# A change to a kernel

A Trainium2 kernel in raw Bass. Each change is traced through the code before it is run; then its result is given, and at the end why.

## The inputs

The reference program's inputs, by name, type and shape:

~~~text
x: float32 [3125, 128]
src: int32 [100000]
dst: int32 [100000]
edge_attr_64: float32 [100000, 64]
edge_type_16: int32 [100000]
L0_gnn_We1: float32 [320, 32]
L0_gnn_be1: float32 [32]
L0_gnn_We2: float32 [32, 128]
L0_gnn_be2: float32 [128]
L0_gnn_Wn1: float32 [256, 64]
L0_gnn_bn1: float32 [64]
L0_gnn_Wn2: float32 [64, 128]
L0_gnn_bn2: float32 [128]
L1_gnn_W: float32 [128, 128]
L1_gnn_a_src: float32 [4, 32]
L1_gnn_a_tgt: float32 [4, 32]
L2_gnn_W: float32 [128, 128]
L2_gnn_a_left: float32 [16, 8]
L2_gnn_a_right: float32 [16, 8]
L2_gnn_bias: float32 [128]
L3_gnn_bases: float32 [8, 128, 128]
L3_gnn_coefficients: float32 [16, 8]
L3_gnn_w_self: float32 [128, 128]
~~~

## The kernel

This version passes the check below. Parts that the changes do not touch are left out, as marked.

~~~python
import math
from contextlib import ExitStack
from itertools import chain
import concourse.bass as bass
from concourse import mybir
ALU = mybir.AluOpType
ACT = mybir.ActivationFunctionType
AX = mybir.AxisListType
F32 = mybir.dt.float32
I32 = mybir.dt.int32
BF16 = mybir.dt.bfloat16
SP, DVE, ACTE = mybir.EngineType.SP, mybir.EngineType.DVE, mybir.EngineType.Activation
F16 = mybir.dt.float16
P = 128
# ... lines 15 to 19 left out
D = 128
# ... lines 21 to 23 left out
TILES = 4
BLOCK = TILES * P
HALF_TILES = TILES // 2
HALF = HALF_TILES * P
N_HALVES = (N_EDGES + N_BINS * (HALF - 1)) // HALF
UNROLL = 16
GROUP = 8
WIDE = 2 * GROUP
# ... lines 32 to 34 left out
EDGE_D = 64
N_REL, N_BASES = 16, 8
HID1, HID2 = 32, 64
IN_D = EDGE_D + HID1
# ... lines 39 to 56 left out
    for _ in extra:
        pass
def pipeline(eng, stages, unroll=UNROLL):
# ... lines 60 to 67 left out
    with eng.Fori(head // unroll, N_BLOCKS // unroll) as i:
        for c in range(unroll):
            for lag, fn in stages:
                at = c - lag
                fn(i * unroll + at, i + at // unroll, at % unroll)
# ... lines 73 to 93 left out
    def sb(self, name, shape, dt=F32):
        return self.ctx.enter_context(self.nc.sbuf_tensor(f"{self.tag}_{name}", shape, dt))
# ... lines 96 to 104 left out
def constants(nc, g):
    with Core(nc, "con") as c:
# ... lines 107 to 109 left out
        def _(gp):
# ... lines 111 to 117 left out
            ch.do(gp.iota(g.iota[:], pattern=[[1, P]], base=1, channel_multiplier=0,
                          allow_small_or_imprecise_dtypes=True))
            ch.do(gp.iota(g.iota_blocks[:], pattern=[[1, N_HALVES]], base=0, channel_multiplier=0,
                          allow_small_or_imprecise_dtypes=True))
            ch.do(gp.iota(g.iota_p[:], pattern=[[0, 1]], base=0, channel_multiplier=1,
                          allow_small_or_imprecise_dtypes=True))
# ... lines 124 to 130 stand in the diff
        (g.be2[:], args["be2"].unsqueeze(1)),
        (g.w1[:], args["W1"]), (g.w2[:], args["W2"]),
        (g.a1[:, 0, :], args["a_src"].rearrange("h f -> (h f)").partition_broadcast(P)),
        (g.a1[:, 1, :], args["a_tgt"].rearrange("h f -> (h f)").partition_broadcast(P)),
        (g.a2[:, 0, :], args["a_left"].rearrange("c h -> (c h)").partition_broadcast(P)),
        (g.a2[:, 1, :], args["a_right"].rearrange("c h -> (c h)").partition_broadcast(P)),
# ... lines 137 to 139 left out
def first_weights(g, args):
    return [
        (g.w0[:, 0:HID1], args["We1"][0:D, :]), (g.w0[:, HID1:IN_D], args["Wn1"][0:D, :]),
        (g.w0[:, IN_D:P], args["We1"][D:2 * D, :]),
        (g.bias0[:, HID1:IN_D], args["bn1"].partition_broadcast(P)),
        (g.bias0[:, IN_D:P], args["be1"].partition_broadcast(P)),
# ... lines 146 to 149 left out
def bin_counts(v, sort, s_count, n):
    for a in range(N_BINS):
        if a >= len(sort.in_bin):
            v.wait_ge(s_count, n + a + 1 - len(sort.in_bin))
        v.tensor_scalar(sort.in_bin[a % len(sort.in_bin)], sort.bin_f[:], float(a), 0.0, ALU.is_equal, ALU.add,
                        accum_out=sort.counts[:, a:a + 1]).then_inc(s_count, 1)
        yield
def block_tables(v, ch, g, sort, turn, bins_i, bins_f, starts):
    s_row, s_col, s_past, s_tab = turn
    total = sort.p_total[:, 0:N_BINS]
    yield ch.do(v.tensor_single_scalar(sort.upto[:], total, float(HALF - 1), ALU.add))
    yield ch.do(v.tensor_copy(sort.blocks_i[:], sort.upto[:]))
    yield ch.do(v.tensor_single_scalar(sort.blocks_i[:], sort.blocks_i[:], HALF.bit_length() - 1,
# ... lines 163 to 165 left out
    ch.do(v.scalar_tensor_tensor(sort.step[:], sort.blocks[:], float(-HALF), total, ALU.mult, ALU.add))
# ... lines 167 to 181 left out
    yield v.scalar_tensor_tensor(starts[:], g.iota_blocks[:, 0:N_HALVES], float(HALF), sort.p_tab[:, 0:N_HALVES],
# ... lines 183 to 208 left out
        ins = v.tensor_single_scalar(p_i[:, bit:bit + 1], p_i[:, 0:1], bit, ALU.logical_shift_right)
# ... lines 210 to 222 left out
    for _ in range(SRC_AT - 4):
# ... lines 224 to 262 left out
def relation_weights(v, g, s_in, s_wall):
# ... lines 264 to 266 left out
    for r in range(0, N_REL, 4):
        wall = g.wall[:, r:r + 4, :]
        for b in range(N_BASES):
            ge(v, s_wall, n)
            v.tensor_tensor(g.part[:] if b else wall, g.bases[:, b, :].unsqueeze(1).broadcast_to(wide),
                            per_base[:, r:r + 4, b:b + 1].broadcast_to(wide), ALU.mult).then_inc(s_wall, 1)
            n += 1
            yield
            if b:
                v.wait_ge(s_wall, n)
                v.tensor_tensor(wall, wall, g.part[:], ALU.add).then_inc(s_wall, 1)
# ... lines 278 to 301 left out
        low, high, less, more = a[:, :, 0:step], a[:, :, size - 1:step - 1:-1], b[:, :, 0:step], b[:, :, step:size]
    else:
        a, b = (w.rearrange("p (n two s) -> p n two s", two=2, s=step) for w in (here, there))
        low, high, less, more = a[:, :, 0, :], a[:, :, 1, :], b[:, :, 0, :], b[:, :, 1, :]
# ... lines 306 to 377 left out
def positions(v, ch, sort, pos_i, s_mm, s_pick, s_pos):
# ... lines 379 to 383 left out
    for a in range(N_BINS):
        if a >= PICKS:
            v.wait_ge(s_pos, a - PICKS + 1)
        ch.do(v.tensor_single_scalar(sort.in_bin[0], sort.bin_f[:], float(a), ALU.is_equal))
        ch.do(v.tensor_tensor_scan(sort.rank[:], sort.in_bin[0], sort.in_bin[0], 0.0, ALU.add, ALU.max))
        ins = v.scalar_tensor_tensor(sort.pick[:, a % PICKS, :], sort.rank[:], sort.base[0:SORT_P, a:a + 1],
                                     sort.in_bin[0], ALU.add, ALU.mult)
# ... lines 391 to 402 left out
def as_blocks(rec_dram):
    return rec_dram.rearrange("(k p t) w -> p k (t w)", p=P, t=HALF_TILES)
def opening(nc, g, args, edges_dram, rec_d_dram):
    with Core(nc, "ord") as c:
# ... lines 407 to 411 left out
        sort.bin_f, hot = c.sb("bin_f", [SORT_P, SORT_J], BF16), c.sb("hot", [SORT_P, SORT_J])
# ... lines 413 to 430 left out
        ht, stage = c.sb("ht", [D, N_ROWS]), c.sb("stage", [P, N_BINS, HID1])
# ... lines 432 to 436 left out
        s_dst, s_src, s_next, s_z, s_v, s_cnt, s_mm, s_flag, s_recs, s_out, s_emp, s_em, s_done, s_sc, s_id, s_vu, \
            s_w0, s_upick, s_upos, s_node, s_back, s_aims, s_tidy, s_put, s_slot, s_mean, s_std, s_rstd, s_h, s_t, \
            s_tc, s_m, s_mc, s_row, s_count = (
                c.sem(n) for n in
                "dst src next z v cnt mm flag recs out emp em done sc id vu w0 upick upos node back aims tidy put "
# ... lines 442 to 448 left out
        def _(sp):
            first, loads = first_weights(g, args), weight_loads(g, args)
            sp.dma_start(dst_i[:], args["dst"].rearrange(by_edge, p=SORT_P)).then_inc(s_dst, 16)
# ... lines 452 to 457 left out
            sp.dma_start(next_i[0:SORT_P - 1, :],
                         args["dst"].rearrange(by_edge, p=SORT_P)[1:SORT_P, 0:1],
# ... lines 460 to 471 left out
            for n in (3, len(groups) - 1):
                bins = slice(0 if n == 3 else 16, groups[n][-1] + 1)
# ... lines 474 to 479 left out
            with sp.If(unsorted > 0):
                sp.wait_ge(s_emp, 2)
                sp.dma_start(as_blocks(rec_d_dram), g.rec_d[:].rearrange("p (k t) w -> p k (t w)", t=HALF_TILES)
                             ).then_inc(s_em, 16)
                sp.wait_ge(s_sc, 16 * SORT_J)
                for n in range(2):
                    blocks = slice(n * SORT_K * BLOCK, (n + 1) * SORT_K * BLOCK)
# ... lines 487 to 495 left out
        def _(act):
            act.wait_ge(s_dst, 16)
            act.copy(dst_f, dst_i[:]).then_inc(s_recs, 1)
            for n, bins in enumerate(chunks):
# ... lines 500 to 504 left out
                here = slice(bins[0], bins[-1] + 1)
# ... lines 506 to 516 left out
            for n in range(len(groups) + 1):
                if n < len(groups):
                    for a in groups[n]:
                        ins = act.activation(g.H[:, a, :], g.X[:, a, :], ACT.Relu, bias=g.std[:, a:a + 1],
# ... lines 521 to 524 left out
                    act.wait_ge(s_t, n)
                    act.copy(ht[:, bins[0] * P:(bins[-1] + 1) * P],
                             p_t[(n - 1) % 2][:, 0:len(bins) * P]).then_inc(s_tc, 1)
        @block.vector
        def _(v):
            ch = Chain(v, s_v)
            v.memset(next_i[:], N_NODES).then_inc(s_z, 1)
            v.memset(g.X[:, FULL, :], 0.0).then_inc(s_z, 1)
            v.memset(eps[:], EPS)
            v.tensor_copy(g.we1_row[EDGE_D:IN_D, :], g.ident[EDGE_D:IN_D, EDGE_D:IN_D]).then_inc(s_z, 1)
            v.wait_ge(s_dst, 16)
            bin_numbers(v, ch, sort, dst_i)
            for n, _ in enumerate(bin_counts(v, sort, s_count, 0)):
                if n == N_BINS - 6:
                    v.wait_ge(s_next, 16)
                    ch.do(v.tensor_copy(next_f[:], next_i[:]))
                    v.wait_ge(s_recs, 1)
                    v.tensor_tensor(hot[:, 0:SORT_J - 1], dst_f[:, 0:SORT_J - 1], dst_f[:, 1:SORT_J], ALU.is_gt)
                    ch.do(v.tensor_tensor(hot[:, SORT_J - 1:SORT_J], dst_f[:, SORT_J - 1:SORT_J], next_f[:], ALU.is_gt))
                    ch.do(v.tensor_reduce(down[:], hot[:], AX.X, ALU.max))
# ... lines 545 to 551 left out
            def keep_nodes(n):
                bins = groups[n]
                here, wide = slice(bins[0], bins[-1] + 1), [P, len(bins), IN_D]
                made = p_m[n % 3][:, 0:len(bins) * P].rearrange("p (a f) -> p a f", f=P)
                v.wait_ge(s_m, n + 1)
                v.tensor_copy(stage[:, here, :], made[:, :, 0:HID1])
                v.tensor_tensor(g.dst0[:, here, :], made[:, :, HID1:P],
                                g.bias0[:, HID1:P].unsqueeze(1).broadcast_to(wide), ALU.add).then_inc(s_mc, 1)
# ... lines 560 to 566 left out
            v.tensor_tensor(g.keep[:, 1:N_HALVES], bins_f[:, 1:N_HALVES], bins_f[:, 0:N_HALVES - 1], ALU.is_equal)
            v.tensor_scalar(g.node[:], bins_f[:], float(P), g.iota_p[:], ALU.mult, ALU.add)
            ch.do(v.tensor_single_scalar(sort.none[0:1, :], g.first[0:1, :], float(N_EDGES - HALF), ALU.min))
# ... lines 570 to 575 left out
            with v.If(unsorted > 0):
# ... lines 577 to 582 left out
                for n in range(2):
# ... lines 584 to 587 left out
                    by_node = sort_rows(v, s_u, slots_a.bitcast(F32), slots_b.bitcast(F32), HALF).bitcast(I32)
# ... lines 589 to 637 left out
        def _(gp):
            gp.iota(recs[:, :, 2], pattern=[[1, SORT_J]], base=0, channel_multiplier=SORT_J).then_inc(s_id, 1)
            gp.iota(recs[:, :, 3].bitcast(F32), pattern=[[1, SORT_J]], base=0, channel_multiplier=SORT_J,
                    allow_small_or_imprecise_dtypes=True).then_inc(s_id, 1)
            gp.memset(g.rec_d[:], 0).then_inc(s_emp, 1)
            gp.wait_ge(s_emp, 1)
            gp.memset(g.rec_d[:, :, 1:2].bitcast(F32), float(-2 * N_ROWS)).then_inc(s_emp, 1)
            gp.iota(g.words[:], pattern=[[1 << INDEX_BIT, WORDS]], base=0,
# ... lines 646 to 649 left out
            with gp.If(unsorted > 0):
                gp.wait_ge(s_done, 1)
                gp.wait_ge(s_em, 16)
                for j in range(SORT_J):
                    gp.indirect_dma_start(rec_d_dram, bass.IndirectOffsetOnAxis(pos_i[:, j:j + 1], axis=0),
                                          recs[:, j, :], None).then_inc(s_sc, 16)
                gp.iota(slot_no, pattern=[[1, BLOCK]], base=0, channel_multiplier=0).then_inc(s_slot, 1)
                gp.iota(row_base, pattern=[[0, 1]], base=0, channel_multiplier=BLOCK,
                        allow_small_or_imprecise_dtypes=True).then_inc(s_slot, 1)
                for n in range(2):
                    gp.wait_ge(s_tidy, n + 1)
                    for j in range(BLOCK):
                        gp.indirect_dma_start(tidy[:, j, :], None, rec_d_dram,
                                              bass.IndirectOffsetOnAxis(slots_a[:, j:j + 1], axis=0)).then_inc(s_put, 16)
TURNS_AT, SUMS_AT = 7, 10
def source_tables(v, ch, g, sort, turn, bins_f, first_s, s_cnt):
# ... lines 666 to 668 left out
    yield ch.do(v.tensor_single_scalar(sort.none[0:1, :], first_s[0:1, :], float(P * WORDS - HALF), ALU.min))
    yield ch.do(v.tensor_copy(g.start_s[:], sort.none[0:1, :]))
THREE = [range(a, min(a + 3, N_BINS)) for a in range(0, N_BINS, 3)]
def span(bins):
    return slice(bins[0], bins[-1] + 1)
# ... lines 674 to 742 left out
        mm = pe.transpose(p_t[n % len(p_t)][:, i * P:(i + 1) * P], g.H[:, a, :], g.ident[:])
# ... lines 744 to 748 left out
def attention_nodes(nc, g, layer, tables):
    heads = 4 if layer == 1 else 8
    f, wide = D // heads, D + 2 * heads
    with Core(nc, f"n{layer}") as c:
# ... lines 753 to 762 left out
        def _(v):
# ... lines 764 to 767 left out
            rows = g.a1 if layer == 1 else g.a2
# ... lines 769 to 823 left out
        def _(sp):
            if layer == 1:
                sp.wait_ge(s_one, 1)
            rows = tables.rearrange("(a n) f -> n a f", a=N_BINS)
            for n in range(2, len(THREE), 3):
                here = slice(THREE[n - 2][0], THREE[n][-1] + 1)
                sp.wait_ge(s_mc, n + 1)
                sp.dma_start(rows[:, here, :], whole[:, here, :]).then_inc(s_row, 16)
            sp.wait_ge(s_row, 48)
def relation_nodes(nc, g, tables):
    with Core(nc, "n3") as c:
# ... lines 835 to 850 left out
        def _(v):
# ... lines 852 to 861 left out
            for a in range(N_BINS):
                if a:
                    next(tables_s, None)
                for part in (0, 2, 4):
                    n = 5 * a + part
                    v.wait_ge(s_m, n + 1)
                    if part == 0:
                        v.tensor_tensor(g.X[:, a, :], g.X[:, a, :], p_m[n % banks][:, 0:D], ALU.add).then_inc(s_mc, 1)
                        continue
                    if part == 2 and a >= ring:
                        v.wait_ge(s_out[a % ring], 16 * (a // ring))
                    v.tensor_copy(stage[:, a % ring, (part - 1) * 512:part * 512], p_m[n % banks][:]).then_inc(s_mc, 1)
# ... lines 874 to 883 left out
        def _(act):
# ... lines 885 to 888 left out
            for a in range(N_BINS):
                for part in (1, 3):
                    n = 5 * a + part
                    act.wait_ge(s_m, n + 1)
                    if part == 1 and a >= ring:
                        act.wait_ge(s_out[a % ring], 16 * (a // ring))
                    act.copy(stage[:, a % ring, (part - 1) * 512:part * 512], p_m[n % banks][:]).then_inc(s_ma, 1)
# ... lines 896 to 903 left out
        def _(pe):
# ... lines 905 to 908 left out
            def out(a, part, w):
                n = 5 * a + part
# ... lines 911 to 932 left out
        def _(sp):
            rows = tables.rearrange("(a n r) f -> a n (r f)", a=N_BINS, n=P)
            for a in range(N_BINS):
                sp.wait_ge(s_mc, 3 * a + 3)
                sp.wait_ge(s_ma, 2 * a + 2)
                sp.dma_start(rows[a], stage[:, a % ring, :]).then_inc(s_out[a % ring], 16)
            for n in range(ring):
                sp.wait_ge(s_out[n], 16 * len(range(n, N_BINS, ring)))
def rec_f(rec, k):
    return rec[:, bass.ds(k * TILES, TILES), 1:2].bitcast(F32).broadcast_to([P, TILES, P])
# ... lines 943 to 947 left out
def halves_of(nc, engine, table, most):
    values = []
    def two(k, b):
        if b % AT_ONCE == 0:
            where = table[0:1, bass.ds(2 * k, 2 * AT_ONCE)]
# ... lines 953 to 957 left out
def tick(eng, sem):
    eng.sem_inc(sem, 1)
def gather_stages(act, gp, rec, words, index, rows, tables, s_ix, s_g, s_tick, s_free, ring=UNROLL):
    per = 16 * TILES * len(rows)
    def lay(k, q, b):
        ge(act, s_g[b], q * per)
        for n, w in enumerate(words):
            ins = act.copy(index[b][:, n, :], rec[:, bass.ds(k * TILES, TILES), w])
        ins.then_inc(s_ix, 1)
    def gather(k, q, b):
        ge(gp, s_free, k - (ring - 1))
        gp.wait_ge(s_ix, k + 1)
        tick(gp, s_tick)
        for n in range(len(rows)):
            for t in range(TILES):
                gp.indirect_dma_start(rows[n][b][:, t, :], None, tables[n],
                                      bass.IndirectOffsetOnAxis(index[b][:, n, t:t + 1], axis=0)).then_inc(s_g[b], 16)
    return lay, gather
def edge_mlp(nc, g, args, edge_attr, edges_dram, rec_d_dram):
    with Core(nc, "mlp") as c:
        hot = [c.sb(f"hot{b}", [P, TILES, P]) for b in range(RING)]
        index = [c.sb(f"index{b}", [P, 2, TILES], I32) for b in range(UNROLL)]
        row = [c.sb(f"row{b}", [P, TILES, IN_D]) for b in range(UNROLL)]
        aim = [c.sb(f"aim{b}", [P, BLOCK], I32) for b in range(UNROLL)]
# ... lines 982 to 988 stand in the diff
        less = c.sb("less", [P, D])
        own = [c.sb(f"own{b}", [P, TILES]) for b in range(2)]
        p_row, p_h1, p_h2, p_sum = (c.ps(n) for n in "row h1 h2 sum".split())
        p_em, p_nm = (c.ps(n, (P, 2 * BLOCK))[:].rearrange("p (h f) -> p h f", h=2)[:, :, 0:HALF]
                      for n in ("em", "nm"))
        s_g, s_tick = c.sems("g", UNROLL), c.sem("tick")
        (s_ix, s_init, s_hot, s_turn, s_turned, s_dst, s_h1, s_h1r, s_em, s_emr, s_h2, s_h2r, s_nm, s_nmr,
         s_sum, s_acc) = (c.sem(n) for n in
                          "ix init hot turn turned dst h1 h1r em emr h2 h2r nm nmr sum acc".split())
        s_e, s_r, s_aim = c.sems("e", UNROLL), c.sems("r", UNROLL), c.sems("aim", UNROLL)
        s_own, s_loc, s_hot_t, s_q, s_neg, s_ord, s_res, s_src = (
            c.sem(n) for n in "own loc hot_t q neg ord res src".split())
        g.source = [g.H[0:SORT_P].rearrange("p a f -> p (a f)")[:, n * SORT_J:(n + 1) * SORT_J].bitcast(I32) for n in range(4)]
        block = c.block()
        src_rows = [r[:, :, EDGE_D:IN_D] for r in row]
        io = (g.rec_d, (0, 2), index, (src_rows,), (g.tab0,), s_ix, s_g, s_tick, s_turn)
        @block.gpsimd
        def _(gp):
            gp.sem_inc(s_init, 1)
            unsorted = gp.value_load(g.unsorted[0:1, 0:1], min_val=0, max_val=1)
            def gather_edges(k, q, b):
                with gp.If(unsorted > 0):
                    for t in range(TILES):
                        gp.indirect_dma_start(row[b][:, t, 0:EDGE_D], None, edge_attr,
                                              bass.IndirectOffsetOnAxis(index[b][:, 1, t:t + 1], axis=0)
# ... lines 1014 to 1016 left out
        def _(sp):
            unsorted = sp.value_load(g.unsorted[0:1, 0:1], min_val=0, max_val=1)
            halves = halves_of(nc, SP, g.start, N_EDGES - HALF)
            def records_to(half):
                return g.rec_d[:, bass.ds(half * HALF_TILES, HALF_TILES), :].rearrange("p t w -> p (t w)")
            def load_run(k, q, b):
                ge(sp, s_turn, k - (UNROLL - 1))
                ge(sp, s_hot_t, k - (UNROLL - 1))
                tick(sp, s_tick)
                for h, start in halves(k, b):
                    edges, tiles = slice(h * HALF, (h + 1) * HALF), slice(h * HALF_TILES, (h + 1) * HALF_TILES)
                    sp.dma_start(records_to(2 * k + h),
                                 edges_dram[bass.ds(start, HALF), :].rearrange("(p t) w -> p (t w)", p=P)
                                 ).then_inc(s_r[b], 16)
                    sp.dma_start(aim[b][:, edges], args["dst"][bass.ds(start, HALF)].partition_broadcast(P)
                                 ).then_inc(s_aim[b], 16)
                    sp.dma_start(row[b][:, tiles, 0:EDGE_D],
                                 edge_attr[bass.ds(start, HALF), :].rearrange("(p t) f -> p t f", p=P)
                                 ).then_inc(s_e[b], 16 * HALF_TILES)
            def load_sorted(k, q, b):
                ge(sp, s_turn, k - (UNROLL - 1))
                ge(sp, s_hot_t, k - (UNROLL - 1))
                tick(sp, s_tick)
                for h in range(2):
                    edges = slice(h * HALF, (h + 1) * HALF)
                    sp.dma_start(records_to(2 * k + h), g.rec_b_dram[bass.ds((2 * k + h) * HALF, HALF), :].rearrange(
                        "(p t) w -> p (t w)", p=P)).then_inc(s_r[b], 16)
                    sp.dma_start(aim[b][:, edges], g.dst_d_dram[bass.ds((2 * k + h) * HALF, HALF)].partition_broadcast(P)
                                 ).then_inc(s_aim[b], 16)
            def load_source(k, q, b):
                if isinstance(k, int) and k == SRC_AT:
                    sp.wait_ge(s_res, 1)
                    for tile, key in zip(g.source, ("src", "dst", "type")):
# ... lines 1050 to 1054 left out
            tick(sp, s_tick)
        @block.scalar
        def _(act):
# ... lines 1058 to 1060 left out
                act.wait_ge(s_r[b], 32 * (q + 1))
                lay(k, q, b)
            def turned(k, q, b):
                act.wait_ge(s_turn, k + 1)
                ge(act, s_h1, k - 1)
                act.copy(row_t[b % 2][:], p_row[0:IN_D, :]).then_inc(s_turned, 1)
# ... lines 1067 to 1073 stand in the diff
                act.activation(em[b % 2][:].rearrange("p (h f) -> p h f", h=2), p_em, ACT.Relu,
                               bias=g.be2[:]).then_inc(s_emr, 1)
            def h2_relu(k, q, b):
                act.wait_ge(s_h2, k + 1)
                ge(act, s_nm, k - 1)
                act.activation(h2[b % 2][:], p_h2[:, 0:HALF], ACT.Relu).then_inc(s_h2r, 1)
            pipeline(act, [(0, lay_both), (3, turned), (5, h2_relu), (4, h1_relu), (4, em_relu)])
        @block.tensor
        def _(pe):
            pe.wait_ge(s_init, 2)
            def turn(k, q, b):
                ge(pe, s_turned, k)
                pe.wait_ge(s_e[b], 16 * TILES * (q + 1))
                pe.wait_ge(s_g[b], 16 * TILES * (q + 1))
                tick(pe, s_tick)
                for t in range(TILES):
                    mm = pe.transpose(p_row[0:IN_D, t * P:(t + 1) * P], row[b][:, t, :], g.ident[:])
# ... lines 1091 to 1104 stand in the diff
            def mm_h1(k, q, b):
# ... lines 1106 to 1131 stand in the diff
                ge(pe, s_nmr, k)
                pe.wait_ge(s_h2r, k + 1)
                tick(pe, s_tick)
                for t in range(2):
                    for n in range(2):
                        rows = slice(n * HID2, (n + 1) * HID2)
                        mm = pe.matmul(p_nm[:, n, t * P:(t + 1) * P], h2[b % 2][rows, t * P:(t + 1) * P],
                                       g.wn2[rows, :], start=True, stop=True)
                mm.then_inc(s_nm, 1)
            def mm_sum(k, q, b):
                ge(pe, s_acc, 2 * k)
                pe.wait_ge(s_hot, k + 1)
                pe.wait_ge(s_nmr, k + 1)
                for t in range(TILES):
                    mm = pe.matmul(half_sum(p_sum, t // HALF_TILES, D + 1), hot[b % RING][:, t, :], nm[b % 2][:, t, :],
                                   start=(t % HALF_TILES == 0), stop=(t % HALF_TILES == HALF_TILES - 1))
                mm.then_inc(s_sum, 1)
            pipeline(pe, [(1, turn), (3, mm_h2), (2, mm_h1), (4, mm_sum), (2, mm_em), (3, mm_nm), (2, mm_q)])
# ... lines 1150 to 1156 stand in the diff
            v.sem_inc(s_init, 1)
            v.wait_ge(s_init, 2)
            def localize(k, q, b):
                words = g.rec_d[:, bass.ds(k * TILES, TILES), :]
                target, edge = words[:, :, 1].bitcast(F32), words[:, :, 3].bitcast(F32)
                v.wait_ge(s_r[b], 32 * (q + 1))
                both = [P, 2, HALF_TILES]
                first, shift = (n[:, bass.ds(2 * k, 2)].unsqueeze(2).broadcast_to(both) for n in (g.first, g.shift))
# ... lines 1165 to 1170 left out
            def make_hot_t(k, q, b):
                v.wait_ge(s_aim[b], 32 * (q + 1))
                ge(v, s_q, k - (RING - 1))
                for h in range(2):
                    ins = aimed(v, g, hot_t[b % RING], aim[b], k, h)
                ins.then_inc(s_hot_t, 1)
# ... lines 1177 to 1184 stand in the diff
                tick(v, s_tick)
                for h, a in dst_bins(k, b):
                    ins = v.tensor_copy(dst[b % RING][:, h:h + 1, :], g.dst0[:, bass.ds(a, 1), :])
                ins.then_inc(s_dst, 1)
            def nm_relu(k, q, b):
                v.wait_ge(s_nm, k + 1)
                ge(v, s_sum, k - 1)
                v.tensor_tensor(nm[b % 2][:, :, 0:D].rearrange("p (h t) f -> p h t f", h=2),
                                p_nm.rearrange("p h (t f) -> p h t f", f=D),
                                less[:].unsqueeze(1).unsqueeze(1).broadcast_to([P, 2, TILES // 2, D]),
                                ALU.max).then_inc(s_nmr, 1)
            unrolled([(5, add_sum(nc, v, g, g.bin_d, p_sum, D + 1, 1, s_sum, s_acc, s_tick)), (4, nm_relu),
                      (0, localize), (0, make_hot_t), (0, bring_dst), (2, make_hot)],
                     source_words(v, g, s_ord, s_res, s_src), 4)
RING = 4
def half_sum(bank, h, width):
    return bank[:, h * HALF:h * HALF + width]
def aimed(v, g, hot_t, aim, k, h):
    edges = slice(h * HALF, (h + 1) * HALF)
    return v.tensor_scalar(hot_t[:, edges].rearrange("n (t p) -> n t p", p=P), aim[:, edges].rearrange(
        "n (p t) -> n t p", p=P), g.node[:, bass.ds(2 * k + h, 1)], None, ALU.is_equal)
def add_sum(nc, v, g, bin_of, p_sum, width, ring, s_sum, s_acc, s_tick):
    bins = halves_of(nc, DVE, bin_of, N_BINS - 1)
    def fn(k, q, b):
        bank = p_sum if ring == 1 else p_sum[b % ring]
        tick(v, s_tick)
        both = bins(k, b)
        v.wait_ge(s_sum, k + 1)
        for h, a in both:
            ge(v, s_acc, 2 * k + h)
            there = g.acc[:, bass.ds(a, 1), 0:width]
            v.tensor_tensor(there, there, half_sum(bank, h, width).unsqueeze(1), ALU.add).then_inc(s_acc, 1)
# ... lines 1217 to 1236 left out
def relation_sum(nc, g):
    with Core(nc, "rel") as c:
        hot = [c.sb(f"hot{b}", [P, TILES, P]) for b in range(UNROLL)]
# ... lines 1240 to 1243 left out
        row = [c.sb(f"row{b}", [P, TILES, D]) for b in range(UNROLL)]
        p_sum, p_iota = [c.ps(f"sum{b}") for b in range(2)], c.ps("iota")
        iota = p_iota[:, 0:P]
        s_g, s_word, s_tick = c.sems("g", UNROLL), c.sems("word", UNROLL), c.sem("tick")
        s_ix, s_hot, s_sum, s_acc, s_node, s_turn, s_loc, s_iota = (
            c.sem(n) for n in "ix hot sum acc node turn loc iota".split())
        block = c.block()
        io = (None, (0,), index, (row,), (g.tab3,), s_ix, s_g, s_tick, s_sum)
        @block.sync
        def _(sp):
            halves = halves_of(nc, SP, g.start_s, P * WORDS - HALF)
            def load(k, q, b):
                ge(sp, s_node, k - (UNROLL - 1))
                tick(sp, s_turn)
                for h, start in halves(k, b):
                    sp.dma_start(word[b][:, h * HALF_TILES:(h + 1) * HALF_TILES],
                                 g.words_dram[bass.ds(start, HALF)].rearrange("(p t) -> p t", p=P)
# ... lines 1261 to 1266 left out
        def _(pe):
            def mm_sum(k, q, b):
                ge(pe, s_acc, 2 * (k - 1))
                pe.wait_ge(s_hot, k + 1)
                pe.wait_ge(s_g[b], 16 * TILES * (q + 1))
                for t in range(TILES):
                    mm = pe.matmul(half_sum(p_sum[b % 2], t // HALF_TILES, D), hot[b][:, t, :], row[b][:, t, :],
                                   start=(t % HALF_TILES == 0), stop=(t % HALF_TILES == HALF_TILES - 1))
# ... lines 1275 to 1277 left out
        def _(v):
            v.tensor_copy(iota, g.iota[:]).then_inc(s_iota, 1)
            v.wait_ge(s_iota, 1)
            def decode(k, q, b):
# ... lines 1282 to 1285 left out
                ge(v, s_hot, k - 1)
                v.tensor_single_scalar(node_i[b % 2][:], word[b][:], KEY_BIT, ALU.logical_shift_right).then_inc(s_node, 1)
                v.wait_ge(s_node, k + 1)
                shift = g.shift_s[:, bass.ds(2 * k, 2)].unsqueeze(2).broadcast_to([P, 2, HALF_TILES])
                v.tensor_tensor(local[b % 2][:].rearrange("p (h t) -> p h t", h=2),
                                node_i[b % 2][:].rearrange("p (h t) -> p h t", h=2), shift, ALU.add).then_inc(s_loc, 1)
            def make_hot(k, q, b):
                ge(v, s_sum, k - (UNROLL - 1))
                v.wait_ge(s_loc, k + 1)
                v.tensor_tensor(hot[b][:], iota.unsqueeze(1).broadcast_to([P, TILES, P]),
                                local[b % 2][:].unsqueeze(2).broadcast_to([P, TILES, P]),
                                ALU.is_equal).then_inc(s_hot, 1)
            pipeline(v, [(0, decode), (0, make_hot), (UNROLL - 4, add_sum(nc, v, g, g.bin_s, p_sum, D, 2, s_sum, s_acc, s_tick))])
def softmax_sum(nc, g, args):
    H, f = 4, D // 4
    W = H * (f + 1)
    ROW = W + H
    LANES = GROUP * H
    cells = [P, GROUP, TILES, H]
    with Core(nc, "gat") as c:
        rows = c.sb("row", [P, WIDE, TILES, ROW])
        index = [c.sb(f"index{b}", [P, 1, TILES], I32) for b in range(WIDE)]
        aim = [c.sb(f"aim{b}", [P, BLOCK], I32) for b in range(RING)]
        hot_t = [c.sb(f"hot_t{b}", [P, BLOCK]) for b in range(RING)]
        hot = [c.sb(f"hot{b}", [P, TILES, P]) for b in range(4)]
# ... lines 1311 to 1316 left out
        same = lane[:, 5 * BLOCK:6 * BLOCK + 1]
        sums = c.sb("sums", [P, 2, 2 * GROUP, ROW])
# ... lines 1319 to 1327 left out
        s_g, s_aim, s_tick = c.sems("g", WIDE), c.sems("aim", RING), c.sem("tick")
        (s_ix, s_init, s_hot_t, s_tgt, s_t, s_low, s_fifth, s_e, s_loc, s_lane, s_laned, s_run, s_top, s_back, s_less,
         s_wgt, s_msg, s_hot, s_sum, s_kept, s_most, s_arg, s_fade, s_part, s_scaled, s_mul, s_acc, s_gap, s_shown) = (
            c.sem(n) for n in ("ix init hot_t tgt t low fifth e loc lane laned run top back less wgt msg hot sum kept "
                               "most arg fade part scaled mul acc gap shown").split())
# ... lines 1333 to 1350 left out
        def _(sp):
            unsorted = sp.value_load(g.unsorted[0:1, 0:1], min_val=0, max_val=1)
            halves = halves_of(nc, SP, g.start, N_EDGES - HALF)
            def aim_run(k, q, b):
                ge(sp, s_hot_t, k - (RING - 1))
                tick(sp, s_tick)
                for h, start in halves(k, b):
                    sp.dma_start(aim[b % RING][:, h * HALF:(h + 1) * HALF],
                                 args["dst"][bass.ds(start, HALF)].partition_broadcast(P)
                                 ).then_inc(s_aim[b % RING], 16)
            def aim_sorted(k, q, b):
                ge(sp, s_hot_t, k - (RING - 1))
                tick(sp, s_tick)
                sp.dma_start(aim[b % RING][:], g.dst_d_dram[bass.ds(k * BLOCK, BLOCK)].partition_broadcast(P)
                             ).then_inc(s_aim[b % RING], 32)
# ... lines 1366 to 1371 left out
        def _(act):
# ... lines 1373 to 1381 left out
            def bring_local(k, n, b, q):
# ... lines 1383 to 1385 left out
                act.copy(local[:, side(b)], here.unsqueeze(3).broadcast_to([P, TILES, GROUP, H])).then_inc(s_loc, 1)
# ... lines 1387 to 1407 left out
            def make_hot(k, q, b):
                act.wait_ge(s_gap, k + 1)
                ge(act, s_sum, k - 3)
                act.activation(hot[b % 4][:], gap[b % 2][:], ACT.Relu, scale=-1.0, bias=1.0).then_inc(s_hot, 1)
            def keep_sum(k, q, b):
                act.wait_ge(s_sum, k + 1)
                ge(act, s_acc, 2 * (k - (WIDE - 1)))
                at = b % GROUP * 2
                act.copy(sums[:, side(b), at:at + 2, :], p_sum[b % 2][:].rearrange("p (h w) -> p h w", h=2)[:, :, 0:ROW]).then_inc(s_kept, 1)
# ... lines 1417 to 1423 left out
        def _(pe):
            pe.wait_ge(s_init, 2)
            def take(k, q, b):
# ... lines 1427 to 1430 left out
                for t in range(TILES):
                    at = t * LANES + b % GROUP * H
# ... lines 1433 to 1445 left out
            def back(k, n, b, q):
                ge(pe, s_wgt, n)
                pe.wait_ge(s_top, n + 1)
                for side_at, lane_from in enumerate((lane_top, lane_mark)):
                    for t in range(TILES):
                        at = (side_at * TILES + t) * LANES
# ... lines 1452 to 1454 left out
            def mm_sum(k, q, b):
                ge(pe, s_kept, k - 1)
                pe.wait_ge(s_hot, k + 1)
# ... lines 1458 to 1464 left out
        def _(v):
# ... lines 1466 to 1471 left out
            def make_hot_t(k, q, b):
                v.wait_ge(s_aim[b % RING], 32 * (4 * q + b // RING + 1))
# ... lines 1474 to 1491 left out
            def tops(k, n, b, q):
# ... lines 1493 to 1495 left out
                v.tensor_tensor(joined[:, :, 1:HALF], far[:, :, 1:HALF], node[:, :, 0:HALF - 1],
                                ALU.is_equal).then_inc(s_run, 1)
# ... lines 1498 to 1510 left out
            def message(k, q, b):
                v.wait_ge(s_wgt, 2 * q + side(b) + 1)
                part = rows[:, b, :, 0:W].rearrange("p t (h f) -> p t h f", h=H)
# ... lines 1514 to 1531 left out
            def scale(k, n, b, q):
# ... lines 1533 to 1535 left out
                part = sums[:, side(b), :, 0:W].rearrange("p i (h f) -> p i h f", h=H)
                v.tensor_tensor(part, part, fade[:, side(b), 1].unsqueeze(3).broadcast_to([P, 2 * GROUP, H, f + 1]),
                                ALU.mult).then_inc(s_scaled, 1)
            bins = halves_of(nc, DVE, g.bin_d, N_BINS - 1)
            def add(k, q, b):
                tick(v, s_tick)
# ... lines 1542 to 1544 left out
                for h, a in both:
                    i, n = b % GROUP * 2 + h, 2 * k + h
                    ge(v, s_acc, n)
                    there = g.acc[:, bass.ds(a, 1), 0:W]
                    split = there.rearrange("p a (h f) -> p (a h) f", h=H)
                    v.tensor_tensor(kept.rearrange("p (h f) -> p h f", h=H), split,
                                    fade[:, side(b), 0, i].unsqueeze(2).broadcast_to([P, H, f + 1]),
                                    ALU.mult).then_inc(s_mul, 1)
                    v.wait_ge(s_mul, n + 1)
                    v.tensor_tensor(there, kept.unsqueeze(1), sums[:, side(b), i, 0:W].unsqueeze(1), ALU.add).then_inc(s_acc, 1)
# ... lines 1555 to 1557 left out
def attention_sum(nc, g, args):
    heads, f = 8, D // 8
    W, T = heads * (f + 1), heads
    with Core(nc, "att") as c:
        hot = [c.sb(f"hot{b}", [P, TILES, P]) for b in range(UNROLL)]
        index = [c.sb(f"index{b}", [P, 1, TILES], I32) for b in range(UNROLL)]
        row = [c.sb(f"row{b}", [P, TILES, heads, f + 1]) for b in range(UNROLL)]
        hot_t = [c.sb(f"hot_t{b}", [P, BLOCK]) for b in range(2)]
        tgt = [c.sb(f"tgt{b}", [P, 2, T]) for b in range(UNROLL)]
        val = [c.sb(f"val{b}", [P, TILES, heads]) for b in range(UNROLL)]
        p_hot = [c.ps(f"hot{b}") for b in range(2)]
        p_t = [c.ps(f"t{b}") for b in range(2)]
        p_sum = [c.ps(f"sum{b}") for b in range(2)]
        p_iota, p_wgt = c.ps("iota"), c.ps("wgt")
        iota, wgt = p_iota[:, 0:P], p_wgt[:, 0:TILES * heads].rearrange("p (t h) -> p t h", t=TILES)
        s_g, s_tick = c.sems("g", UNROLL), c.sem("tick")
        (s_ix, s_hot, s_turn, s_turned, s_tgt, s_t, s_read, s_val, s_wgt, s_msg, s_sum, s_acc) = (
            c.sem(n) for n in "ix hot turn turned tgt t read val wgt msg sum acc".split())
        s_mrg, s_out, s_swap, s_iota, s_in, s_wall = (c.sem(n) for n in "mrg out swap iota in wall".split())
        g.bases, g.coef = c.sb("bases", [D, N_BASES, D]), c.sb("coef", [P, N_REL * N_BASES])
        g.part = c.sb("part", [D, 4, D])
        block = c.block()
        flat = [r[:].rearrange("p t h f -> p t (h f)") for r in row]
        io = (g.rec_d, (0,), index, (flat,), (g.tab2,), s_ix, s_g, s_tick, s_sum)
# ... lines 1582 to 1591 left out
        def _(act):
            lay = gather_stages(act, None, *io)[0]
            bins = halves_of(nc, ACTE, g.bin_d, N_BINS - 1)
            def bring_tgt(k, q, b):
                ge(act, s_t, k - (UNROLL - 1))
                tick(act, s_tick)
                for h, a in bins(k, b):
                    ins = act.copy(tgt[b][:, h:h + 1, :], g.tgt[:, bass.ds(a, 1), 0:T])
                ins.then_inc(s_tgt, 1)
            def turned(k, q, b):
                act.wait_ge(s_turn, k + 1)
                ge(act, s_t, k - 1)
                act.copy(hot_t[b % 2][:], p_hot[b % 2][:]).then_inc(s_turned, 1)
# ... lines 1605 to 1610 left out
        def _(pe):
            def turn(k, q, b):
                ge(pe, s_turned, k - 1)
                pe.wait_ge(s_hot, k + 1)
                for t in range(TILES):
                    mm = pe.transpose(p_hot[b % 2][:, t * P:(t + 1) * P], hot[b][:, t, :], g.ident[:])
                mm.then_inc(s_turn, 1)
            def take(k, q, b):
# ... lines 1619 to 1621 left out
                for t in range(TILES):
                    mm = pe.matmul(p_t[b % 2][:, t * T:(t + 1) * T], hot_t[b % 2][:, t * P:(t + 1) * P],
                                   tgt[b][:, t // HALF_TILES, :], start=True, stop=True)
                mm.then_inc(s_t, 1)
            def mm_sum(k, q, b):
                ge(pe, s_acc, 2 * (k - 1))
                pe.wait_ge(s_msg, k + 1)
                for t in range(TILES):
                    mm = pe.matmul(half_sum(p_sum[b % 2], t // HALF_TILES, W), hot[b][:, t, :], flat[b][:, t, :],
                                   start=(t % HALF_TILES == 0), stop=(t % HALF_TILES == HALF_TILES - 1))
# ... lines 1632 to 1634 left out
        def _(v):
            v.tensor_copy(iota, g.iota[:]).then_inc(s_iota, 1)
            v.wait_ge(s_iota, 1)
            def make_hot(k, q, b):
                ge(v, s_sum, k - (UNROLL - 1))
                v.tensor_tensor(hot[b][:], iota.unsqueeze(1).broadcast_to([P, TILES, P]), rec_f(g.rec_d, k),
                                ALU.is_equal).then_inc(s_hot, 1)
# ... lines 1642 to 1650 left out
            def message(k, q, b):
                v.wait_ge(s_wgt, k + 1)
                v.tensor_copy(row[b][:, :, :, f], wgt)
                for t in range(TILES):
                    ins = v.tensor_tensor(row[b][:, t, :, 0:f], row[b][:, t, :, 0:f],
                                          wgt[:, t, :].unsqueeze(2).broadcast_to([P, heads, f]), ALU.mult)
                ins.then_inc(s_msg, 1)
            unrolled([(0, make_hot), (3, score), (4, message),
                      (6, add_sum(nc, v, g, g.bin_d, p_sum, W, 2, s_sum, s_acc, s_tick))],
                     chain(merged_rows(v, g, s_mrg, s_swap), relation_weights(v, g, s_in, s_wall)), UNROLL)
def graph_layers(nc, args, out):
    g = Shared()
    with ExitStack() as ctx:
        def sb(name, shape, dt=F32):
            return ctx.enter_context(nc.sbuf_tensor(name, shape, dt))
        def dram(name, shape, dt=F32):
            return nc.dram_tensor(name, shape, dt).ap()
        g.ident, g.ones, g.earlier = sb("ident", [P, P]), sb("ones", [P, P]), sb("earlier", [P, P])
        g.iota, g.iota_blocks = sb("iota", [P, P]), sb("iota_blocks", [P, N_HALVES])
        g.rec_d = sb("rec_d", [P, N_POS // P, DW], I32)
# ... lines 1671 to 1677 left out
        g.iota_p, g.node, g.keep = sb("iota_p", [P, 1]), sb("node", [P, N_HALVES]), sb("keep", [P, N_HALVES])
        g.dst_d_dram, g.rec_b_dram = dram("dst_d_dram", [N_POS], I32), dram("rec_b_dram", [N_POS, DW], I32)
        g.start, g.unsorted = sb("start", [1, N_HALVES], I32), sb("unsorted", [1, 1], I32)
        g.first, g.shift = sb("first", [P, N_HALVES]), sb("shift", [P, N_HALVES])
        g.wall = sb("wall", [D, N_REL, D])
        edges_dram = dram("edges_dram", [N_EDGES, DW], I32)
# ... lines 1684 to 1690 stand in the diff
        constants(nc, g)
        g.p_i, g.counts = sb("p_i", [P, LEVELS], I32), sb("counts_s", [SORT_P, N_BINS])
        g.H, g.TMP = sb("H", [P, N_BINS, D]), sb("TMP", [P, N_BINS, D])
        g.mu, g.var, g.std = (sb(n, [P, N_BINS]) for n in ("mu", "var", "std"))
        g.acc = sb("acc", [P, N_BINS, 136])
        g.den, g.tgt = sb("den", [P, N_BINS, 8]), sb("tgt", [P, N_BINS, 8])
        g.dst0 = g.TMP[:, :, 0:IN_D]
# ... lines 1698 to 1708 left out
_INS = {
    "x": "x", "src": "src", "dst": "dst", "edge_attr": "edge_attr_64", "type": "edge_type_16",
    "We1": "L0_gnn_We1", "be1": "L0_gnn_be1", "We2": "L0_gnn_We2", "be2": "L0_gnn_be2",
# ... lines 1712 to 1722 left out
    arrays, args = {}, {}
# ... lines 1724 to 1726 left out
        args[short] = nc.dram_tensor(f"in_{name}", a.shape, _mybir.dt.from_np(a.dtype), kind="ExternalInput").ap()
# ... lines 1728 to 1731 left out
~~~

## The check

Each version is built for the chip and then run in the instruction-level simulator with its race detector on. The run must end, and the outputs must be finite and agree with the reference within bounds. A version can fail by a data race, a semaphore race, a deadlock, NaN or inf, wrong values, a read of memory that it has not written, or a refusal by the build. The simulator fills memory that was never written with NaN and refuses most reads of bytes that still belong to an earlier tile.

## Change 1, to the kernel above

~~~diff
--- before.py
+++ after.py
@@ -124,7 +124,8 @@
 def weight_loads(g, args):
     return [
         (g.we1_row[0:EDGE_D, :], args["We1"][2 * D:2 * D + EDGE_D, :]),
-        (g.we2[0:HID1, :], args["We2"]), (g.we2[HID2:HID2 + HID1, :], args["We2"]),
+        (g.we2[0:HID1, :], args["We2"]), (g.we2[HID1:HID2, :], args["We2"]),
+        (g.we2[HID2:IN_D, :], args["We2"]), (g.we2[IN_D:P, :], args["We2"]),
         (g.wn1_msg[:], args["Wn1"][D:2 * D, :]),
         (g.wn2[0:HID2, :], args["Wn2"]), (g.wn2[HID2:P, :], args["Wn2"]),
         (g.bn2[:], args["bn2"].partition_broadcast(P)),
@@ -982,7 +983,7 @@
         hot_t = [c.sb(f"hot_t{b}", [P, BLOCK]) for b in range(RING)]
         dst = [c.sb(f"dst{b}", [P, 2, IN_D]) for b in range(RING)]
         row_t = [c.sb(f"row_t{b}", [IN_D, BLOCK]) for b in range(2)]
-        h1 = [c.sb(f"h1{b}", [IN_D, HALF]) for b in range(2)]
+        h1 = [c.sb(f"h1{b}", [P, P]) for b in range(2)]
         em = [c.sb(f"em{b}", [P, BLOCK]) for b in range(2)]
         h2 = [c.sb(f"h2{b}", [P, HALF]) for b in range(2)]
         nm = [c.sb(f"nm{b}", [P, TILES, D + 1]) for b in range(2)]
@@ -1067,7 +1068,7 @@
             def h1_relu(k, q, b):
                 act.wait_ge(s_h1, k + 1)
                 ge(act, s_em, k - 1)
-                act.activation(h1[b % 2][:], p_h1[0:IN_D, 0:HALF], ACT.Relu).then_inc(s_h1r, 1)
+                act.activation(h1[b % 2][:], p_h1[:, 0:P], ACT.Relu).then_inc(s_h1r, 1)
             def em_relu(k, q, b):
                 act.wait_ge(s_em, k + 1)
                 ge(act, s_h2, k - 1)
@@ -1091,14 +1092,15 @@
                 mm.then_inc(s_turn, 1)
             def sides(b):
                 edges = (slice(0, HALF), slice(HALF, BLOCK))
-                return [(n, edges[n], p_h1[n * HID2:n * HID2 + HID1, 0:HALF],
-                         p_h2[n * HID2:(n + 1) * HID2, 0:HALF]) for n in range(2)]
+                return [(n, edges[n], p_h2[n * HID2:(n + 1) * HID2, 0:HALF]) for n in range(2)]
+            def quarters():
+                return [(t, slice(t * P, (t + 1) * P), slice(t * HID1, (t + 1) * HID1)) for t in (0, 2, 1, 3)]
             def mm_q(k, q, b):
                 ge(pe, s_h2r, k)
                 pe.wait_ge(s_hot_t, k + 1)
                 pe.wait_ge(s_dst, k + 1)
                 tick(pe, s_tick)
-                for n, edges, to_h1, to_h2 in sides(b):
+                for n, edges, to_h2 in sides(b):
                     mm = pe.matmul(to_h2, dst[b % RING][:, n, 0:HID2], hot_t[b % RING][:, edges],
                                    start=True, stop=False)
                 mm.then_inc(s_q, 1)
@@ -1106,26 +1108,26 @@
                 ge(pe, s_h1r, k)
                 pe.wait_ge(s_hot_t, k + 1)
                 pe.wait_ge(s_dst, k + 1)
-                for n, edges, to_h1, to_h2 in sides(b):
-                    pe.matmul(to_h1, dst[b % RING][:, n, HID2:IN_D], hot_t[b % RING][:, edges], start=True, stop=False)
+                for t, edges, rows in quarters():
+                    pe.matmul(p_h1[rows, 0:P], dst[b % RING][:, t // HALF_TILES, HID2:IN_D], hot_t[b % RING][:, edges],
+                              start=True, stop=False)
                 pe.wait_ge(s_turned, k + 1)
                 tick(pe, s_tick)
-                for n, edges, to_h1, to_h2 in sides(b):
-                    mm = pe.matmul(to_h1, g.we1_row[:], row_t[b % 2][:, edges], start=False, stop=True)
+                for t, edges, rows in quarters():
+                    mm = pe.matmul(p_h1[rows, 0:P], g.we1_row[:], row_t[b % 2][:, edges], start=False, stop=True)
                 mm.then_inc(s_h1, 1)
             def mm_em(k, q, b):
                 ge(pe, s_emr, k)
                 pe.wait_ge(s_h1r, k + 1)
                 tick(pe, s_tick)
-                for n in range(2):
-                    rows = slice(n * HID2, n * HID2 + HID1)
-                    mm = pe.matmul(p_em[:, n, :], g.we2[rows, :], h1[b % 2][rows, :],
-                                   start=True, stop=True)
+                for t, edges, rows in quarters():
+                    mm = pe.matmul(p_em[:, t // HALF_TILES, t % HALF_TILES * P:(t % HALF_TILES + 1) * P], g.we2[rows, :],
+                                   h1[b % 2][rows, :], start=True, stop=True)
                 mm.then_inc(s_em, 1)
             def mm_h2(k, q, b):
                 pe.wait_ge(s_emr, k + 1)
                 tick(pe, s_tick)
-                for n, edges, to_h1, to_h2 in sides(b):
+                for n, edges, to_h2 in sides(b):
                     mm = pe.matmul(to_h2, g.wn1_msg[:], em[b % 2][:, edges], start=False, stop=True)
                 mm.then_inc(s_h2, 1)
             def mm_nm(k, q, b):
@@ -1150,7 +1152,6 @@
         @block.vector
         def _(v):
             ch = Chain(v, s_neg)
-            v.memset(p_h1[:], 0.0)
             for b in range(2):
                 v.memset(nm[b][:, :, D:D + 1], 1.0)
             ch.do(v.tensor_single_scalar(less[:], g.bn2[:], -1.0, ALU.mult))
@@ -1177,8 +1178,11 @@
             def make_hot(k, q, b):
                 v.wait_ge(s_loc, k + 1)
                 ge(v, s_sum, k - (RING - 1))
-                v.tensor_tensor(hot[b % RING][:], g.iota[:].unsqueeze(1).broadcast_to([P, TILES, P]),
-                                rec_f(g.rec_d, k), ALU.is_equal).then_inc(s_hot, 1)
+                tick(v, s_tick)
+                for t in range(TILES):
+                    ins = v.tensor_scalar(hot[b % RING][:, t, :], g.iota[:],
+                                          g.rec_d[:, bass.ds(k * TILES + t, 1), 1].bitcast(F32), None, ALU.is_equal)
+                ins.then_inc(s_hot, 1)
             dst_bins = halves_of(nc, DVE, g.bin_d, N_BINS - 1)
             def bring_dst(k, q, b):
                 ge(v, s_q, k - (RING - 1))
@@ -1684,7 +1688,7 @@
         g.X = sb("X", [P, N_BINS, D])
         g.w0 = sb("w0", [D, P])
         g.we1_row = sb("we1_row", [IN_D, HID1])
-        g.we2, g.wn1_msg = sb("we2", [IN_D, D]), sb("wn1_msg", [D, 64])
+        g.we2, g.wn1_msg = sb("we2", [P, D]), sb("wn1_msg", [D, 64])
         g.wn2, g.bn2, g.be2, g.bias0 = sb("wn2", [P, D]), sb("bn2", [P, D]), sb("be2", [P, 1]), sb("bias0", [P, P])
         g.w1, g.w2, g.w_self = sb("w1", [D, D]), sb("w2", [D, D]), sb("w_self", [D, D])
         g.a1, g.a2, g.bias2 = sb("a1", [P, 2, D]), sb("a2", [P, 2, D]), sb("bias2", [P, D])
~~~

### Trace

1. Hunks in order.
 - `weight_loads`: two `we2` loads become four, at partitions 0:32, 32:64, 64:96 and 96:128.
 - `h1` changes from [96, 256] to [128, 128], two buffers.
 - `h1_relu` reads `p_h1[:, 0:P]`.
 - `sides` loses its `p_h1` part, and `quarters` is new, with order t = 0, 2, 1, 3.
 - `mm_h1` makes four column pieces of `p_h1`. `mm_em` makes four K=32 matmuls into `p_em`. `mm_q` and `mm_h2` only unpack differently.
 - `v.memset(p_h1[:], 0.0)` is removed.
 - `make_hot` becomes a tick on `s_tick` and four `tensor_scalar` operations.
 - `g.we2` becomes [128, 128].

2. Weight loads. With `HID1, HID2 = 32, 64` and `IN_D = EDGE_D + HID1` = 96, the four destinations have 32 rows each. `args["We2"]` filled `we2[0:HID1, :]` before, so it has 32 rows. Every quadrant therefore holds a full copy of We2. The loop that issues `loads` and its waits are left out, so whether a hard-coded count there still fits cannot be checked. All 128 rows of `we2` have a writer in print.

3. Space. `h1` shrinks from 1024 to 512 bytes per partition per buffer. `we2` still has 512 bytes per partition. Nothing grows in the free dimension.

4. `mm_h1`, block k. For t=0, the stationary operand is `dst[...][:, 0, 64:96]` (K=128, M=32), the moving operand is `hot_t[:, 0:128]`, and the output is `p_h1[0:32, 0:128]`. For t=2, half 1 and edges 256:384 go to rows 64:96. For t=1, half 0 and edges 128:256 go to rows 32:64. For t=3, half 1 and edges 384:512 go to rows 96:128. Does one `start=True` destroy another group's bits? The Trainium skill's PSUM page says that the zero region is the bank times the quadrants written. The four outputs are four different quadrants, so each group keeps its bits until its `start=False` matmul. Those second matmuls use `we1_row` (96 rows, M=32) at the same four places. Start partitions 0, 32, 64 and 96 are legal column tiles. Both passes span more than 64 rows, so they use all row groups: one row tile and four column tiles, which may share a bank.

5. Removed memset. It covered rows that no matmul wrote, 32:64 and 96:128, and of these the old activation read 32:64, in `p_h1[0:IN_D, 0:HALF]`. Now `p_h1[:, 0:P]` reads 128 partitions by 128 columns, and step 4 writes exactly these. `act.wait_ge(s_h1, k + 1)` follows the last of the eight matmuls. Columns 128:512 are never read. Was the memset tied to a wait? It had no increment, and `v.sem_inc(s_init, 1)` still stands. The NaN suspicion closes.

6. `h1` reuse. `h1_relu` for k waits `ge(act, s_em, k - 1)`, so `mm_em` of block k-2, which read the same parity, is done. `mm_h1` waits `ge(pe, s_h1r, k)`, so `p_h1` has been read for k-1. `s_h1`, `s_h1r` and `s_em` still rise by one per block.

7. `mm_em` numerically. t=0 goes to `p_em[:, 0, 0:128]`, t=1 to `p_em[:, 0, 128:256]`, t=2 to `p_em[:, 1, 0:128]`, and t=3 to `p_em[:, 1, 128:256]`. Edges t*128 land in the order that `em_relu` expects. Each matmul has `start=True, stop=True`. The second one into a bank clears bits but no data, and nothing accumulates afterwards. The values are right if each write completes undisturbed.

8. `mm_em` by banks and row tiles. `p_em` is `c.ps("em", (P, 2 * BLOCK))`: 1024 fp32 is 4096 bytes, hence two banks, one per h. Rows 0:32 put t=0 on row tile 0, and rows 32:64 put t=1 on row tile 32. Rows 64:96 are tile 64, and 96:128 are tile 96. The issue sequence is:
 - tile 0 to bank 0, columns 0:128;
 - tile 64 to bank 1, columns 0:128;
 - tile 32 to bank 0, columns 128:256;
 - tile 96 to bank 1, columns 128:256.
 All have M=128, so each writes all four partition quadrants. Does anything keep the first and third apart? Before the loop stand `ge(pe, s_emr, k)`, `pe.wait_ge(s_h1r, k + 1)` and one tick. Between the matmuls there is no wait, and only the last has `.then_inc(s_em, 1)`.

9. Does queue order suffice? The Trainium skill's TensorE page says that matmuls start and end in program order, but that those on different row groups run concurrently, starting about 4 ns apart. Each streams 128 columns, which takes at least 53 ns. One interposed matmul on a third row group does not hold back the third instruction. The PSUM page says that different row tiles cannot access one bank at the same time, that software must order them, and that two such writes into one bank and quadrant raise the collision error at four or more fp32 columns. Here there are 128 columns. Disjoint columns of the bank do not help.

10. Comparison with the old lines. The old `mm_em` used rows 0:32 for bank 0 and rows 64:96 for bank 1, one row tile per bank. `mm_nm` writes `p_nm[:, n, ...]` from rows n*64 to n*64+64, again one row tile per bank, for both t. `p_row`, `p_h2` and `p_sum` take matmuls that span all row groups. So the new `mm_em` is the first printed place in `edge_mlp` where one bank receives two row tiles. The alternating order 0, 2, 1, 3 separates neighbours only. The conflict occurs in block 0 and every later block.

11. `make_hot`. For k and t, `g.rec_d[:, bass.ds(k * TILES + t, 1), 1].bitcast(F32)` is [128, 1], a 4-byte scalar at one value per partition. `aimed` uses a [P, 1] scalar as well. `localize` uses `words[:, :, 1].bitcast(F32)`. The result equals `iota == target` per tile, as before. `v.wait_ge(s_loc, k + 1)` stays before it, and `ge(v, s_sum, k - (RING - 1))` protects the ring of 4. The increment sits on the last of four in-order Vector operations, so `s_hot` still rises once per block. VectorE is strict FIFO, so that increment follows the other three.

12. The tick. It adds one to `s_tick` per block. No printed line waits on `s_tick`, so no count is disturbed.

13. Weighing. The missing memset, `p_h1` zero regions, buffer reuse and `make_hot` close on printed lines. The remaining fault is in `mm_em`: unordered writes from row tiles 0 and 32 to one bank, and from 64 and 96 to the other. It arises at the first block whatever the other engines do. The one doubt is whether the check's detector models concurrency between row tiles. If it does, the first failure is a PSUM bank conflict. If it runs matmuls strictly in turn, the values come out right and the version passes.

Verdict before the run: it fails with a data race (chance of passing: 34 in 100).

### Result

The version failed with a data race.

~~~text
PsumBankConflict: PSUM bank conflict (core 0): PE WRITE(mlp_ps_em) and the earlier PE WRITE(mlp_ps_em) both use PSUM bank 4, partitions 0-31, and nothing orders them: the earlier instruction is PE instruction #72 and engine PE is only synchronized with PE instructions through #71. PSUM collision: two Tensor Engine matmuls from different row tiles (stationary operands at SBUF partitions 0 and 32, tiling mode 32x128) write the same PSUM bank quadrant (partitions 0-127 and 0-127) without ordering. The PE array runs different row tiles of one tiling mode concurrently; on trn2 this is NRT error 1004 (PSUM_COLLISION) at 4 or more fp32 columns per matmul and silently wrong sums at 1-2 columns.
Prior Instruction I-10863 :  PE Matmult out=[dt.float32@mlp_ps_em_set:[[1024, 128], [1, 128]]] in=[dt.float32@mlp_h10_set:[[128, 32], [1, 128]], dt.float32@we2_set:[[128, 32], [1, 128]]] start_tensor_calc=True stop_tensor_calc=True tile_size=(32, 128) tile_position=(0, 0) 
Current Instruction I-10865 :  PE Matmult out=[dt.float32@mlp_ps_em_set+128:[[1024, 128], [1, 128]]] in=[dt.float32@mlp_h10_set+4096:[[128, 32], [1, 128]], dt.float32@we2_set+4096:[[128, 32], [1, 128]]] start_tensor_calc=True stop_tensor_calc=True tile_size=(32, 128) tile_position=(32, 0) 
~~~

## Trying a fix

Steps 8 and 9 found it: PE instruction #72 is t=0 and I-10865 is t=1, row tiles 0 and 32, both on bank 4 of `p_em`. Tiles 64 and 96 conflict alike. All eight banks are taken, and the repair here makes the second pair wait for the first.

~~~diff
--- before.py
+++ after.py
@@ -998,6 +998,6 @@
                           "ix init hot turn turned dst h1 h1r em emr h2 h2r nm nmr sum acc".split())
         s_e, s_r, s_aim = c.sems("e", UNROLL), c.sems("r", UNROLL), c.sems("aim", UNROLL)
-        s_own, s_loc, s_hot_t, s_q, s_neg, s_ord, s_res, s_src = (
-            c.sem(n) for n in "own loc hot_t q neg ord res src".split())
+        s_own, s_loc, s_hot_t, s_q, s_neg, s_ord, s_res, s_src, s_pair = (
+            c.sem(n) for n in "own loc hot_t q neg ord res src pair".split())
         g.source = [g.H[0:SORT_P].rearrange("p a f -> p (a f)")[:, n * SORT_J:(n + 1) * SORT_J].bitcast(I32) for n in range(4)]
         block = c.block()
@@ -1122,6 +1122,10 @@
                 tick(pe, s_tick)
                 for t, edges, rows in quarters():
+                    if t == 1:
+                        pe.wait_ge(s_pair, k + 1)
                     mm = pe.matmul(p_em[:, t // HALF_TILES, t % HALF_TILES * P:(t % HALF_TILES + 1) * P], g.we2[rows, :],
                                    h1[b % 2][rows, :], start=True, stop=True)
+                    if t == 2:
+                        mm.then_inc(s_pair, 1)
                 mm.then_inc(s_em, 1)
             def mm_h2(k, q, b):
~~~

Matmuls complete in program order, so the increment of t=2 also covers t=0, and t=1 and t=3 start after both. Blocks are already kept apart by `ge(pe, s_emr, k)`. The new semaphore rises once per block, and each increment follows the previous wait. One more semaphore is needed. Still unproven are the fourth copy of `we2`, whose load wait is likely in a left-out line, and `make_hot`. These weigh little against a pass. Chance of passing: 85 in 100.

The patched version passed the check.

The run confirms that one wait per block removes the conflict and that the four `we2` copies and the new `make_hot` pass with it; the patched version was not run on a chip. The patch cures the fault. It gives up the overlap of the first pair of matmuls with the second, while t=0 with t=2, and t=1 with t=3, may still overlap. The printed code shows no other bank that takes two row tiles.

## Why change 1 failed

The deciding rule, in the PSUM page of the Trainium skill and in the message: different row tiles of one tiling mode may not write one quadrant of a bank at once, even at disjoint columns, and software must order them. Before the change each bank of `p_em` took a single row tile, so queue order was enough.

A chip would be harmed: the page measures error 1004 at four or more fp32 columns, and each matmul here writes 128. No such chip run was made.

The trace in hindsight. The forecast was right. Steps 8 and 9 decided it, and they hold. The result settles the doubt of step 13: the detector does model row tiles of one tiling mode as concurrent. Step 2 left open whether a hard-coded count of weight loads fits; its lines are left out, but the patched version keeps the four `we2` loads and passes.

To carry over. When a change splits a matmul's contraction into smaller partition ranges, list the stationary start partition, the output bank and the output's partition quadrants of each piece. Two row tiles of one tiling mode that write the same quadrant of one bank need an order between them even at disjoint columns, and queue order or a matmul issued between them does not give it.
